# A change to a kernel

A Trainium2 kernel in raw Bass. Each change is traced through the code before it is run; then its result is given, and at the end why.

## The inputs

From the reference program:

~~~python
kernel_name = 'mk_seq_preln_d4_jaxref_r8_b746d8'
~~~

The reference program's inputs, by name, type and shape:

~~~text
L0_attn_x: float32 [8, 512, 128]
L0_attn_ln_gamma: float32 [128]
L0_attn_ln_beta: float32 [128]
L0_attn_w_qkv: float32 [128, 384]
L0_attn_b_qkv: float32 [384]
L0_attn_w_out: float32 [128, 128]
L0_attn_b_out: float32 [128]
L0_ffn_Wg: float32 [16, 128]
L0_ffn_bias_corr: float32 [16]
L0_ffn_W1: float32 [16, 64, 128]
L0_ffn_W2: float32 [16, 128, 64]
L0_ffn_Ws1: float32 [128, 128]
L0_ffn_Ws2: float32 [128, 128]
L1_attn_Wq: float32 [128, 128]
L1_attn_bq: float32 [128]
L1_attn_Wk: float32 [128, 128]
L1_attn_bk: float32 [128]
L1_attn_Wv: float32 [128, 128]
L1_attn_bv: float32 [128]
L1_attn_Wp: float32 [128, 128]
L1_attn_bp: float32 [128]
L1_ffn_Wqkv: float32 [384, 128]
L1_ffn_bqkv: float32 [384]
L1_ffn_Wo: float32 [128, 128]
L1_ffn_bo: float32 [128]
L1_ffn_g1: float32 [128]
L1_ffn_be1: float32 [128]
L1_ffn_g2: float32 [128]
L1_ffn_be2: float32 [128]
L1_ffn_Wg: float32 [8, 128]
L1_ffn_W1: float32 [8, 128, 512]
L1_ffn_b1: float32 [8, 512]
L1_ffn_W2: float32 [8, 512, 128]
L1_ffn_b2: float32 [8, 128]
L2_attn_W_in: float32 [128, 512]
L2_attn_conv_w: float32 [256, 4]
L2_attn_conv_b: float32 [256]
L2_attn_W_x: float32 [256, 33]
L2_attn_w_dt: float32 [256]
L2_attn_b_dt: float32 [256]
L2_attn_A_log: float32 [256, 16]
L2_attn_D: float32 [256]
L2_attn_W_out: float32 [256, 128]
L2_ffn_gate_w: float32 [8, 128]
L2_ffn_expert_bias: float32 [8]
L2_ffn_w_up: float32 [8, 512, 128]
L2_ffn_w_down: float32 [8, 128, 512]
L3_attn_Wq: float32 [128, 128]
L3_attn_bq: float32 [128]
L3_attn_Wk: float32 [128, 128]
L3_attn_bk: float32 [128]
L3_attn_Wv: float32 [128, 128]
L3_attn_bv: float32 [128]
L3_attn_Wo: float32 [128, 128]
L3_ffn_Wr: float32 [8, 128]
L3_ffn_A: float32 [8, 64, 128]
L3_ffn_Bw: float32 [8, 128, 64]
~~~

## The kernel

This version passes the check below. Parts that the changes do not touch are left out, as marked.

~~~python
from contextlib import ExitStack
import concourse.bass as bass
import numpy as np
from concourse import mybir
F32 = mybir.dt.float32
BF16, I32 = mybir.dt.bfloat16, mybir.dt.int32
ALU = mybir.AluOpType
ACT = mybir.ActivationFunctionType
AX = mybir.AxisListType
P = 128
B, T, C = 8, 512, 128
NT = T // P
H, HD = 16, 8
GH = 4
NG = H // GH
TERMS = [(0, 0), (1, 0), (2, 0), (0, 1), (1, 1), (0, 2)]
KT = len(TERMS) * HD
TOP_HALF = -65536
NEG = -3.0e10
# ... lines 20 to 27 stand in the diff
E8, FF, NF = 8, 512, 4
SB, SH, SD = 8, 4, 32
DI, DS, DC = 256, 16, 4
# ... lines 31 to 40 left out
PACK_C = [("win", 512), ("convw", 8), ("convb", 2), ("wxd", 256), ("wxb", 256), ("wxc", 256),
          ("wdt", 2), ("bdt", 2), ("alog", 32), ("dcol", 2), ("wout", 256), ("gw", 8), ("eb", 8),
          ("wup", 4096), ("wdn", 4096), ("wq3", 128), ("wk3", 128), ("wv3", 128), ("wo3", 128),
# ... lines 44 to 50 stand in the diff
    def __init__(self, tensor, pack):
        self.tensor, self.at, o = tensor, {}, 0
        for name, n in pack:
            self.at[name] = (o, n)
# ... lines 55 to 58 left out
class Chain:
    def __init__(self, sem):
        self.sem, self.n = sem, 0
    def __call__(self, eng, instruction):
        self.n += 1
        instruction.then_inc(self.sem, 1)
        eng.wait_ge(self.sem, self.n)
# ... lines 66 to 68 left out
        self.named, self.order = {}, {}
# ... lines 70 to 90 left out
def take_turns(programs):
    due = [[next(p), n, p] for n, p in enumerate(programs)]
    while due:
        first = min(due, key=lambda d: (d[0], d[1]))
# ... lines 95 to 100 left out
def build(nc, x, pa, pb, pc, pk, pkb, b2, sel_y, out):
    top = ExitStack()
    with top:
        def sb(ctx, name, shape, dt=F32):
            return ctx.enter_context(nc.sbuf_tensor(name, shape, dt))
# ... lines 106 to 109 left out
        kb = Pieces(sb(top, "kb", [P, width(PACK_KB)], BF16), PACK_KB)
        ident, identb = kc("ident"), kb("identb")
# ... lines 112 to 145 left out
        def run_lanes(lanes):
            with nc.Block() as block:
                @block.vector
                def _(dve):
                    take_turns(lanes("vector", dve))
                @block.gpsimd
                def _(gp):
                    take_turns(lanes("gpsimd", gp))
                @block.scalar
                def _(act):
                    take_turns(lanes("scalar", act))
                @block.sync
                def _(sp):
                    take_turns(lanes("sync", sp))
                @block.tensor
                def _(pe):
# ... lines 162 to 164 left out
        def run(streams_stages):
            with nc.Block() as block:
# ... lines 167 to 169 left out
                def _(dve):
                    take_turns(programs("vector", dve))
                @block.gpsimd
                def _(gp):
                    take_turns(programs("gpsimd", gp))
                @block.scalar
                def _(act):
                    take_turns(programs("scalar", act))
                @block.sync
                def _(sp):
                    take_turns(programs("sync", sp))
                @block.tensor
                def _(pe):
# ... lines 183 to 185 left out
        def chain_of(stages, first):
            def program(name, eng):
                start = first
                for stage, length, entry in stages:
                    yield start
                    if entry is not None and (name != "sync" or "sync" in stage):
                        eng.wait_ge(*entry)
# ... lines 193 to 214 left out
        def norm_gpsimd(st, gp, t=0.0):
# ... lines 216 to 224 left out
        def tiles(bank):
            return bank.rearrange("p (t c) -> p t c", t=NT)
        def attention(st, tag, src, wq, wk, wv, wo, bq, bk, bv, bo, scale, causal, corners, swapped,
# ... lines 228 to 230 left out
            res, base, hT, h = buf["x"], buf["base"], buf["hT"], buf["h"]
            MAXB, VALB = bank[:, 0, :], bank[:, 3, :]
            room = Room(st)
            stacked = room([P, 2, H * T // 2])
            Qs, Ks = (stacked[:, i].bitcast(BF16).rearrange("p (h t) -> p h t", h=H) for i in range(2))
# ... lines 236 to 253 left out
            def max_at(g, u):
                return M0 + g * PERIOD + u * U
# ... lines 256 to 259 left out
            def vector(dve):
# ... lines 261 to 302 left out
                for g in range(NG + 1):
                    for u in range(16):
                        if g < NG:
                            yield max_at(g, u) + 0.2
                            dve.wait_ge(S("max_scored"), 16 * g + u + 1)
# ... lines 308 to 331 left out
                dve.tensor_tensor(res[:, :, :], base[:, :, :], tiles(bank[:, 1, :]), ALU.add).then_inc(S("done"), 1)
            def gpsimd(gp):
# ... lines 334 to 345 left out
                gp.memset(stacked[:, 1], 0.0).then_inc(S("cleared"), 1)
                yield 9.0
                chain(gp, gp.memset(vaug, 0.0))
                gp.memset(vaug[:, :, :, HD:HD + 1], 1.0).then_inc(S("vaug_set"), 2)
                yield 14.0
                gp.wait_ge(*S.once("normed"))
                frm = res
                if double:
                    chain(gp, gp.tensor_tensor(base[:, :, :], res[:, :, :], src[:, :, :], ALU.add))
                    frm = base
# ... lines 356 to 361 left out
            def scalar(act):
# ... lines 363 to 367 left out
                for g in range(NG):
                    for u in range(16):
                        yield score_at(g, u) + 0.2
                        n, kt = 16 * g + u, u // GH
                        if n >= 8 and n % 4 == 0:
                            act.wait_ge(S("av_done"), n // 4 - 1)
                        act.wait_ge(S("scored"), n + 1)
                        act.activation(prob[:, kt % 2, u % GH, first_query[kt]:T], bank[:, 1 + n % 2, first_query[kt]:T],
                                       ACT.Exp, scale=scale).then_inc(S("exped"), 1)
# ... lines 377 to 380 left out
                    act.activation(oT, VALB, ACT.Copy).then_inc(S("av_taken"), 1)
            def sync(sp):
# ... lines 383 to 385 left out
                for i in range(3):
                    yield t + 10.0 + 2 * i
                    sp.wait_ge(S("parts_ready"), i + 1)
                    sp.dma_start(scratch[i].rearrange("q p t -> p q t"), parts[:, i]).then_inc(S("parts_stored"), 16)
                    yield t + 12.0 + 2 * i
                    sp.wait_ge(S("parts_stored"), 16 * (i + 1))
                    n, first = 3 - i, (0, 3, 5)[i]
                    if i == 0:
                        sp.wait_ge(S("cleared"), 1)
                    sp.dma_start(Ks[first * HD:(first + n) * HD, :, :].rearrange("p h t -> p (h t)"),
                                 of_part(scratch[i:i + 1, 1]).broadcast_to([n, HD, H * T])).then_inc(S("grouped"), 16)
                    n, first = i + 1, (5, 3, 0)[i]
                    sp.dma_start(Qs[first * HD:(first + n) * HD, :, :].rearrange("p h t -> p (h t)"),
                                 of_part(scratch[0:n, 0])).then_inc(S("grouped"), 16)
                sp.dma_start(Ks[KT:KT + 1, :, :], kb("ones", H)).then_inc(S("grouped"), 16)
                for g in range(NG):
                    yield max_at(g, 16) + 0.8
                    sp.wait_ge(S("negmax_ready"), g + 1)
                    sp.dma_start(Qs[KT:KT + 1, g * GH:(g + 1) * GH, :], negm[:, g, :]).then_inc(S("negmax_placed"), 16)
            def tensor(pe):
# ... lines 406 to 424 left out
                def max_unit(g, u):
                    n, h, j = 16 * g + u, g * GH + u // NT, u % NT
                    yield max_at(g, u)
                    if n == 0:
                        pe.wait_ge(S("grouped"), 16 * 7)
                        pe.wait_ge(S("qk_taken"), 1 if swapped else 2)
# ... lines 431 to 436 left out
                    to = max_bank(u)
                    masks = []
                    if causal:
                        masks = [(j * P, kb("causal"))]
                    if corners and j == 0:
                        masks = [(T - P, kb("cornB"))]
                    if corners and j == NT - 1:
                        masks = [(0, kb("cornA"))]
# ... lines 445 to 448 left out
                    m.then_inc(S("max_scored"), 1)
                def score_unit(g, u):
                    n, kt, head = 16 * g + u, u // GH, g * GH + u % GH
                    q0 = first_query[kt]
                    yield score_at(g, u)
                    if n % 16 == 0:
                        pe.wait_ge(S("negmax_placed"), 16 * (g + 1))
# ... lines 456 to 460 left out
                    masks = []
                    if causal:
                        masks = [(q0, kb("causalT"))]
                    if corners and kt == NT - 1:
                        masks = [(0, kb("cornA"))]
                    if corners and kt == 0:
                        masks = [(T - P, kb("cornB"))]
# ... lines 468 to 471 left out
                    i.then_inc(S("scored"), 1)
                def value_pack(a):
                    g, kt = divmod(a, NT)
# ... lines 475 to 477 left out
                    q0 = first_query[kt]
# ... lines 479 to 483 left out
                def turn_maxima(g):
                    yield max_at(g, 16)
                    pe.wait_ge(S("max_reduced"), 16 * (g + 1))
                    pe.transpose(MAXB[0:16, 0:P], mx[:, g, :], ident).then_inc(S("max_turned"), 1)
# ... lines 488 to 514 left out
                pe.wait_ge(S("o_normed"), NG)
# ... lines 516 to 523 left out
            return program, length, S.once("done")
        def rep(piece):
            return piece.unsqueeze(1).broadcast_to([P, NT, C])
        def attention_all(tag, xres, w, scale, slot, causal=False, swapped=None, double=None, bo=None,
                          load=None, store=None):
            wq, wk, wv, wo, bq, bk, bv = w
# ... lines 530 to 540 stand in the diff
                flat = banks.rearrange("p a b t -> p (a b) t")
                M, Sc, V, G = flat[:, 0:3, :], flat[:, 3:5, :], flat[:, 5:7, :], flat[:, 7, :]
                used = {}
                def S(name):
                    if name not in used:
                        used[name] = pool[len(used)]
                    return used[name]
                links = {"vector": Chain(S("vector_chain")), "gpsimd": Chain(S("gpsimd_chain"))}
                first_query = [P * kt if causal else 0 for kt in range(NT)]
                keys = [P * (j + 1) if causal else T for j in range(NT)]
                NGB = B * NG
                def at(s):
# ... lines 553 to 558 stand in the diff
                    else:
                        eng.wait_ge(S("qk_taken"), 2 * (b + 1))
                order = []
                for g in range(NGB):
                    for m in range(16):
                        order.append((g, m))
                        if g and m == 1:
                            order.append((g - 1, 16))
                order.append((NGB - 1, 16))
# ... lines 568 to 583 stand in the diff
                                              ALU.mult).then_inc(S("max_read"), 1)
                def vector_values(dve):
                    link = links["vector"]
                    for g in range(NGB):
                        b, own = divmod(g, NG)
                        yield at(16 * g + 23.5)
# ... lines 590 to 598 left out
                def vector_batch(dve, b):
# ... lines 600 to 628 left out
                    dve.tensor_tensor(vaug[:, b % 3, :, :, 0:HD],
                                      G.rearrange("p (j h d) -> p j h d", j=NT, h=H),
                                      bv.rearrange("p (h d) -> p h d", h=H).unsqueeze(1).broadcast_to([P, NT, H, HD]),
                                      ALU.add).then_inc(S("v_ready"), 1)
# ... lines 633 to 654 stand in the diff
                    veps, rstd, nmean, again = (small[:, i, :] for i in range(4))
                    yield t + 1.3
                    gp.wait_ge(S("moments"), b + 1)
# ... lines 658 to 660 left out
                    own = rstd
                    if double:
# ... lines 663 to 667 left out
                        own = again
# ... lines 669 to 671 left out
                    for j in range(NT):
                        i = gp.tensor_scalar(h[:, j, :], x[:, j, :], nmean[:, j:j + 1], own[:, j:j + 1], ALU.add, ALU.mult)
                    i.then_inc(S("h_ready"), 1)
                    if swapped:
                        yield t + 15.5
                        gp.wait_ge(S("qk_taken"), 4 * (b + 1))
                        gp.tensor_tensor(q32[:, :, :], q32[:, :, :], ro[:, :, :], ALU.add).then_inc(S("rotated"), 1)
# ... lines 679 to 694 stand in the diff
                        link(gp, i)
                        link(gp, gp.tensor_tensor(own, own, x, ALU.add))
                        i = gp.tensor_tensor(own, own, rep(bo), ALU.add)
                    elif bo is not None:
                        i = gp.tensor_tensor(own, x, rep(bo), ALU.add)
# ... lines 700 to 702 left out
                def scalar_core(act):
                    for g in range(NGB):
                        for u in range(16):
                            n, kt = 16 * g + u, u // GH
# ... lines 707 to 709 left out
                            act.wait_ge(S("scored"), n + 1)
                            act.activation(prob[:, n % 8, first_query[kt]:T], Sc[:, n % 2, first_query[kt]:T],
                                           ACT.Exp, scale=scale).then_inc(S("exped"), 1)
                def scalar_maxima(act):
                    for k, (g, m) in enumerate(order):
                        if m < 16:
                            continue
# ... lines 717 to 726 stand in the diff
                        act.wait_ge(S("av_done"), 4 * (g + 1))
                        if g:
                            act.wait_ge(S("o_turned"), g)
                        act.activation(oT[:, :], V[:, g % 2, :], ACT.Copy).then_inc(S("av_taken"), 1)
                def scalar_batch(act, b):
# ... lines 732 to 736 left out
                    if double:
                        act.activation(hT[:, :], G, ACT.Identity, bias=double[1],
                                       scale=double[0]).then_inc(S("hT_ready"), 1)
                    else:
                        act.activation(hT[:, :], G, ACT.Copy).then_inc(S("hT_ready"), 1)
                    if swapped:
# ... lines 743 to 756 stand in the diff
                            i.then_inc(S("qk_taken"), 1)
                    yield t + (21.5 if swapped else 16.0)
                    act.wait_ge(S("rest_ready"), b + 1)
                    act.activation(parts[:, 1], r32[:, :, :], ACT.Copy).then_inc(S("mid_ready"), 1)
                    yield at(64 * b + 75)
# ... lines 762 to 764 left out
                    act.activation(hT2[:, :], V[:, 1, :], ACT.Copy).then_inc(S("oT_ready"), 1)
                def sync_set(sp):
                    yield 0.0
# ... lines 768 to 797 stand in the diff
                        sp.dma_start(store[:, b, :, :], xres[:, b, :, :]).then_inc(S("x_stored"), 16)
# ... lines 799 to 837 stand in the diff
                        pe.wait_ge(S("exped"), 4 * (a + 1))
                        if kt == 0:
                            if g % NG == 0:
                                pe.wait_ge(S("v_ready"), b + 1)
                            if g >= 2:
                                pe.wait_ge(S("o_normed"), g - 1)
                            if g % NG == 1 and b:
                                pe.wait_ge(S("done"), b)
                        q0 = first_query[kt]
                        for hl in range(GH):
                            i = pe.matmul(V[32 * hl:32 * hl + 32, g % 2, q0:T], vaug[:, b % 3, kt, g % NG * GH + hl, :],
                                          prob[:, (4 * a + hl) % 8, q0:T], start=kt == 0, stop=kt == NT - 1,
                                          skip_group_check=True)
                        i.then_inc(S("av_done"), 1)
# ... lines 852 to 862 stand in the diff
                            values(a)
                def tensor_values(pe):
                    for g in range(NGB):
                        yield at(16 * g + 22)
# ... lines 867 to 870 left out
                def tensor_batch(pe, b):
# ... lines 872 to 874 left out
                    if b:
                        pe.wait_ge(S("qk_taken"), (4 if swapped else 2) * b)
# ... lines 877 to 902 left out
                    turn(pe, onorm[:, :, :], V[:, 1, :]).then_inc(S("o_back"), 1)
                    yield at(64 * b + 77)
                    pe.wait_ge(S("oT_ready"), b + 1)
                    for j in range(NT):
# ... lines 907 to 913 stand in the diff
                def all_lanes(name, eng):
                    return [lane(eng) for lane in lanes[name]] + [batches[name](eng, b) for b in range(B)]
                run_lanes(all_lanes)
# ... lines 917 to 919 left out
        def rank(st, dve, big, vals, n, ranks, t=NT):
            link = st.chain["vector"]
            shape = [P, t, n, n]
            other, own = vals.unsqueeze(2).broadcast_to(shape), vals.unsqueeze(3).broadcast_to(shape)
# ... lines 924 to 931 left out
        def load_constants(block):
            @block.sync
            def _(sp):
# ... lines 935 to 938 left out
            def _(dve):
# ... lines 940 to 942 left out
            def _(gp):
# ... lines 944 to 947 left out
        def load_weights(pairs):
            def body(block):
                @block.sync
                def _(sp):
# ... lines 952 to 958 left out
        def load_x(st, views):
            def sync(sp):
                yield 0.0
                for own, v in views:
                    sp.dma_start(own, v).then_inc(st.sem("x_loaded"), 16)
            return {"sync": sync}, 3.0, (st.sem("x_loaded"), 16 * len(views))
        def store_x(st, views):
            def sync(sp):
                yield 0.0
                for own, v in views:
                    sp.dma_start(v, own).then_inc(st.sem("x_stored"), 16)
# ... lines 970 to 996 left out
        def moe0(st, wa, tag):
# ... lines 998 to 1006 left out
            def vector(dve):
# ... lines 1008 to 1020 left out
                hi, lo = (gsc[:, i].rearrange("p t g q -> p (t g) q") for i in range(2))
# ... lines 1022 to 1063 left out
                dve.tensor_tensor(x_sb[:, :, :], x_sb[:, :, :], tiles(bank[:, 3, :]), ALU.add).then_inc(S("done"), 1)
# ... lines 1065 to 1070 left out
            def scalar(act):
                yield 7.0
                act.wait_ge(S("logits"), 1)
                act.activation(elog, bank[:, 3, 0:NT * E0].rearrange("p (t e) -> p t e", t=NT), ACT.Exp,
                               scale=-1.0).then_inc(S("exp_logits"), 1)
# ... lines 1076 to 1124 left out
            xres = sb(ctx, "xres", [P, B, NT, C])
# ... lines 1126 to 1348 left out
                dve.tensor_tensor(x_sb[:, :, :], h_sb[:, :, :], base[:, :, :], ALU.add).then_inc(S("done"), 1)
# ... lines 1350 to 1393 left out
        def mamba(st, wc, acoef, sel_sum):
# ... lines 1395 to 1404 left out
            G = room([96, 2, 8, T], BF16)
# ... lines 1406 to 1478 left out
                dve.tensor_tensor(x_sb[:, :, :], x_sb[:, :, :], tiles(bank[:, 0, :]), ALU.add).then_inc(S("done"), 1)
# ... lines 1480 to 1527 left out
            def sync(sp):
                scratch = dt_dram[st.index]
                for i in range(3):
# ... lines 1531 to 1540 left out
                    sp.dma_start(G[32 * i:32 * i + 32, :, :, :].rearrange("l q b t -> l (q b) t"),
                                 scratch[i].rearrange("q (b l) t -> l (q b) t", l=32)).then_inc(S("grouped"), 16)
            def tensor(pe):
# ... lines 1544 to 1560 left out
                pe.wait_ge(S("grouped"), 48)
# ... lines 1562 to 1593 left out
        def moe2(st, wc):
            buf, link = st.buf, st.chain["vector"]
            bank = banks[:, st.index]
            x_sb, y_sb, h_sb, hT, base = buf["x"], buf["y"], buf["h"], buf["hT"], buf["base"]
# ... lines 1598 to 1600 left out
            parts = experts(st, S, 12.0, 7.4, ACT.Gelu, wc("wup"), wc("wdn"), None, lg[:, 5], acc, hbuf, "centred")
# ... lines 1602 to 1613 left out
            def vector(dve):
# ... lines 1615 to 1644 left out
                dve.tensor_tensor(x_sb[:, :, :], h_sb[:, :, :], base[:, :, :], ALU.add).then_inc(S("done"), 1)
# ... lines 1646 to 1650 left out
            def gpsimd(gp):
# ... lines 1652 to 1654 left out
                gp.tensor_tensor(base[:, :, :], x_sb[:, :, :], y_sb[:, :, :], ALU.add).then_inc(S("base_ready"), 1)
# ... lines 1656 to 1658 left out
        def lora3(st, wc):
            buf, link = st.buf, st.chain["vector"]
            bank = banks[:, st.index]
            x_sb, y_sb, hT, base = buf["x"], buf["y"], buf["hT"], buf["base"]
# ... lines 1663 to 1665 left out
            def vector(dve):
# ... lines 1667 to 1671 left out
                dve.tensor_copy(cls, hT[:, 0:1].broadcast_to([P, P])).then_inc(S("hT_ready"), 1)
# ... lines 1673 to 1685 left out
                pair = gt[:, 5].rearrange("p (c two) -> p c two", two=2)
                dve.tensor_copy(gt[0:64, 7, 0:4], pair[0:64, :, 0])
                dve.tensor_copy(gt[64:128, 7, 0:4], pair[64:128, :, 1]).then_inc(S("gates_ready"), 1)
# ... lines 1689 to 1691 left out
                dve.tensor_tensor(x_sb[:, :, :], base[:, :, :], tiles(bank[:, 2, :]), ALU.add).then_inc(S("done"), 1)
            def gpsimd(gp):
# ... lines 1694 to 1696 left out
                gp.tensor_tensor(base[:, :, :], x_sb[:, :, :], y_sb[:, :, :], ALU.add).then_inc(S("base_ready"), 1)
            def scalar(act):
# ... lines 1699 to 1701 left out
                for c in range(4):
# ... lines 1703 to 1706 left out
                    act.activation(mid[:, c, :], bank[:, c % 2, :], ACT.Copy, scale=gt[:, 7, c:c + 1]).then_inc(S("mid_ready"), 1)
# ... lines 1708 to 1728 left out
        with ExitStack() as ctx:
# ... lines 1730 to 1735 left out
            def decay_rates(block):
                @block.scalar
                def _(act):
                    act.activation(acoef[:, :], wc("alog"), ACT.Exp).then_inc(load_sem, 1)
                @block.vector
                def _(dve):
# ... lines 1742 to 1746 left out
            def plan_c(st, n):
                own, b = st.buf["x"][:, :, :], bass.ds(n, 1)
# ... lines 1749 to 1752 left out
                yield attention(st, "a3_", st.buf["y"], wc("wq3"), wc("wk3"), wc("wv3"), wc("wo3"),
                                c3[:, 0:1], c3[:, 1:2], wc("bv3"), None, float(HD) ** -0.5, False, True,
                                None, None, False)
# ... lines 1756 to 1761 stand in the diff
    sel16 = np.zeros((P, 8, P), np.float32)
    for e in range(E0):
        sel16[[e, e + E0, e + 2 * E0], e // 2, (e % 2) * 64:(e % 2 + 1) * 64] = 1
    sel_y = np.zeros((P, 4, 32), np.float32)
# ... lines 1766 to 1770 left out
    causal = np.where(p[None, :] > p[:, None], NEG, 0.0)
    corner_a, corner_b = np.zeros((P, P)), np.zeros((P, P))
    corner_a[P - 1, 0] = NEG
    corner_b[0, P - 1] = NEG
    same = np.where(p[None, :] % 16 == p[:, None] % 16, 0.0, NEG)
    sel_g = np.zeros((P, 4, P))
    for part in range(3):
        for j in range(4):
# ... lines 1779 to 1785 stand in the diff
    cos = np.cos(angle)[rows // 2].astype(np.float32)
    sin = (np.sin(angle)[rows // 2] * np.where(rows % 2 == 0, -1.0, 1.0)[:, None]).astype(np.float32)
    return np.concatenate([ident, tri16], 1), kb, sel_y.reshape(P, P), cos, sin
def kernel(**inputs):
# ... lines 1790 to 1792 left out
    def row(v):
        return np.broadcast_to(v.reshape(1, -1), (P, v.size))
    def packed(pieces, pack):
        for (name, n) in pack:
            assert pieces[name].shape == (P, n), (name, pieces[name].shape)
        return np.ascontiguousarray(np.concatenate([pieces[name] for name, _ in pack], 1))
# ... lines 1799 to 1819 stand in the diff
        "wq": wqkv[0:128].T, "wk": wqkv[128:256].T, "wv": wqkv[256:384].T, "wo": a["L1_ffn_Wo"].T,
        "cols": np.stack([bqkv[0:128], bqkv[128:256]], 1), "bv": row(bqkv[256:384]), "bo": row(a["L1_ffn_bo"]),
        "g1": row(a["L1_ffn_g1"]), "be1": row(a["L1_ffn_be1"]), "g2": row(a["L1_ffn_g2"]),
        "be2": row(a["L1_ffn_be2"]), "wg": a["L1_ffn_Wg"].T,
        "b1": a["L1_ffn_b1"].reshape(32, 128).T,
# ... lines 1825 to 1855 left out
~~~

## The check

Each version is built for the chip and then run in the instruction-level simulator with its race detector on. The run must end, and the outputs must be finite and agree with the reference within bounds. A version can fail by a data race, a semaphore race, a deadlock, NaN or inf, wrong values, a read of memory that it has not written, or a refusal by the build. The simulator fills memory that was never written with NaN and refuses most reads of bytes that still belong to an earlier tile. The race detector takes semaphore waits and drains, with what follows from them, as order. Queue order serves between TensorE's matmuls and transposes, except in the row-tile case below; on another engine it does not order a compute instruction's write after an earlier compute instruction's read, whatever the distance. It also counts as data races, when nothing orders them, two engines on one PSUM bank and 32-partition quadrant, reads included; two matmuls from different row tiles of one tiling mode into one bank and quadrant; and two Pool instructions in which different Q7 cores both read or both write the same 16 partitions, the cores being counted from each operand's start partition. A wait on an engine's compute instruction covers its earlier compute instructions. Most reads of SBUF or PSUM bytes last written under another tensor's name are refused, padding included.

## Change 1, to the kernel above

~~~diff
--- before.py
+++ after.py
@@ -20,8 +20,9 @@
 EPS = 1e-5
 OFFSET_A, OFFSET_C = 11.0, 11.0
 DEPTH = 28
-LEAD_IN = 92
-LAST = P - 1
+LEAD_IN = 110
+HALF = P // 2
+LAST = HALF - 1
 LOG1P = [0.999999969882, -0.499994931336, 0.33319096488, -0.248429790329, 0.191059928245,
          -0.13663213965, 0.0782255570325, -0.0295049865433, 0.00523262925133]
 E0, I0 = 16, 64
@@ -44,7 +45,9 @@
           ("cols3", 2), ("bv3", 128), ("wr3", 8), ("a3", 512), ("b3", 512)]
 PACK_K = [("ident", 128), ("tri16", 256)]
 PACK_KB = [("identb", 128), ("causal", 128), ("causalT", 128), ("cornA", 128), ("cornB", 128),
-           ("block", 512), ("selG", 512), ("ones", 512), ("sel16", 1024)]
+           ("block", 512), ("selG", 512), ("ones", 512), ("sel16", 1024),
+           ("maxL0", 128), ("maxL1", 128), ("scoreL0", 128), ("scoreL1", 128),
+           ("maxR0", 64), ("maxR1", 64), ("scoreR0", 64), ("scoreR1", 64)]
 def width(pack):
     return sum(n for _, n in pack)
 class Pieces:
@@ -530,11 +533,11 @@
             with ExitStack() as ctx:
                 def room(name, shape, dt=F32):
                     return sb(ctx, tag + name, shape, dt)
-                Qs, Ks = room("Qs", [P, 2, H, T], BF16), room("Ks", [P, 2, H, T], BF16)
+                Qs, Ks = room("Qs", [P, 4, H // 2, T], BF16), room("Ks", [P, 4, H // 2, T], BF16)
                 vaug, prob = room("vaug", [P, 3, NT, H, 32]), room("prob", [P, 8, T])
                 q32, r32, ro = room("q32", [P, 2, T]), room("r32", [P, 2, T]), room("ro", [P, 2, T])
                 parts = room("parts", [P, 3, 2, T], BF16)
-                h, base = room("h", [P, NT, C]), room("base", [P, 2, NT, C])
+                h, base = room("h", [P, NT, C]), room("base", [P, 3, NT, C])
                 hT, hT2, oT, onorm = room("hT", [P, T]), room("hT2", [P, T]), room("oT", [P, T]), room("onorm", [P, NT, C])
                 stats, mom, small = room("stats", [P, NT, 6]), room("mom", [P, NT, 2]), room("small", [P, 8, NT])
                 mx, negm, rden = room("mx", [P, 2, 16]), room("negm", [16, 2, P], BF16), room("rden", [P, 2, NT, GH])
@@ -553,6 +556,8 @@
                     return 60.0 + s * slot
                 def begin(b):
                     return at(64 * b - LEAD_IN)
+                def tri_table(name, lo):
+                    return kb(name)[lo:lo + HALF, :]
                 def wait_high(eng, b):
                     if swapped:
                         eng.wait_ge(S("high_ready"), b + 1)
@@ -568,16 +573,17 @@
                 def max_at(g, m):
                     return at(16 * (g + 1) + 1 - DEPTH) + 0.1 if m == 16 else at(16 * g + m - DEPTH)
                 def max_of(g, m):
-                    return 4 * (g % NG) + m // NT, m % NT
+                    par, pair, j = (m + 1) % 2, m // 8, m // 2 % NT
+                    return par, 2 * (g % NG) + pair, j, par * 8 + pair * NT + j
                 def vector_core(dve):
                     for k, (g, m) in enumerate(order):
                         yield max_at(g, m) + 0.35
                         if m == 16 and g >= 2:
-                            dve.wait_ge(S("negmax_placed"), 16 * (g - 1))
+                            dve.wait_ge(S("negmax_placed"), 32 * (g - 1))
                         dve.wait_ge(S("max_scored"), k + 1)
                         if m < 16:
-                            j = m % NT
-                            dve.tensor_reduce(mx[:, g % 2, m:m + 1], M[:, k % 3, 0:keys[j]], AX.X,
+                            _, _, j, col = max_of(g, m)
+                            dve.tensor_reduce(mx[:, g % 2, col:col + 1], M[:, k % 3, 0:keys[j]], AX.X,
                                               ALU.max).then_inc(S("max_read"), 1)
                         else:
                             dve.tensor_scalar(negm[:, g % 2, :], M[0:16, k % 3, 0:P], -1.0, None,
@@ -633,22 +639,18 @@
                     yield at(64 * b + 79.5)
                     dve.wait_ge(S("base_ready"), b + 1)
                     dve.wait_ge(S("out_projected"), b + 1)
-                    dve.tensor_tensor(xres[:, b, :, :], base[:, b % 2, :, :], tiles(V[:, 1, :]),
+                    dve.tensor_tensor(xres[:, b, :, :], base[:, b % 3, :, :], tiles(V[:, 1, :]),
                                       ALU.add).then_inc(S("done"), 1)
-                def scalar_set(act):
-                    yield 0.0
-                    act.activation(Ks[:, 0, :, :], kb("ones").unsqueeze(1).broadcast_to([P, H, T]),
-                                   ACT.Copy, scale=0.0).then_inc(S("Ks_cleared_0"), 1)
                 def vector_set(dve):
-                    yield begin(0) + 0.5
-                    dve.memset(Qs[:, 0, :, :], 0.0).then_inc(S("Qs_cleared_0"), 1)
+                    for n in range(4):
+                        yield begin(0) + (0.5 if n < 2 else 21.0)
+                        dve.memset(Qs[:, n, :, :], 0.0).then_inc(S("cleared"), 1)
+                        dve.memset(Ks[:, n, :, :], 1.0).then_inc(S("cleared"), 1)
                 def gpsimd_set(gp):
                     for n in range(3):
                         yield begin(0) + (6.0 if n == 0 else 25.0)
                         links["gpsimd"](gp, gp.memset(vaug[:, n, :, :, :], 0.0))
                         gp.memset(vaug[:, n, :, :, HD:HD + 1], 1.0).then_inc(S("vaug_set"), 1)
-                    gp.memset(Qs[:, 1, :, :], 0.0).then_inc(S("Qs_cleared_1"), 1)
-                    gp.memset(Ks[:, 1, :, :], 0.0).then_inc(S("Ks_cleared_1"), 1)
                 def gpsimd_batch(gp, b):
                     t, link = begin(b), links["gpsimd"]
                     x = xres[:, b]
@@ -679,16 +681,16 @@
                     yield t + (19.0 if swapped else 13.5)
                     wait_high(gp, b)
                     if b:
-                        gp.wait_ge(S("grouped"), 192 * b)
+                        gp.wait_ge(S("grouped"), 384 * b)
                     gp.tensor_tensor(r32[:, :, :], q32[:, :, :], parts[:, 0], ALU.subtract).then_inc(S("rest_ready"), 1)
                     yield t + (22.5 if swapped else 17.0)
                     gp.wait_ge(S("rest_ready"), b + 1)
                     gp.wait_ge(S("mid_ready"), b + 1)
                     gp.tensor_tensor(parts[:, 2], r32[:, :, :], parts[:, 1], ALU.subtract).then_inc(S("low_ready"), 1)
                     yield t + (25.0 if swapped else 19.5)
-                    if b >= 2:
-                        gp.wait_ge(S("done"), b - 1)
-                    own = base[:, b % 2]
+                    if b >= 3:
+                        gp.wait_ge(S("done"), b - 2)
+                    own = base[:, b % 3]
                     if double:
                         for j in range(NT):
                             i = gp.tensor_scalar(own[:, j, :], x[:, j, :], nmean[:, j:j + 1], rstd[:, j:j + 1], ALU.add, ALU.mult)
@@ -717,10 +719,12 @@
                         yield max_at(g, m) + 1.6
                         act.wait_ge(S("max_read"), k + 1)
                         if g:
-                            act.wait_ge(S("negmax_placed"), 16 * g)
-                        own = GH * (g % NG)
-                        act.dma_start(Qs[LAST:P, g // NG % 2, own:own + GH, :],
-                                      negm[:, g % 2, :]).then_inc(S("negmax_placed"), 16)
+                            act.wait_ge(S("negmax_placed"), 32 * g)
+                        own = 2 * (g % NG)
+                        for par in range(2):
+                            at_row = HALF * par + LAST
+                            act.dma_start(Qs[at_row:at_row + 1, g // NG % 4, own:own + 2, :],
+                                          negm[8 * par:8 * par + 8, g % 2, :]).then_inc(S("negmax_placed"), 16)
                 def scalar_values(act):
                     for g in range(NGB):
                         yield at(16 * g + 20.5)
@@ -743,14 +747,14 @@
                         yield t + 18.0
                         act.wait_ge(S("rotated"), b + 1)
                         if b:
-                            act.wait_ge(S("grouped"), 192 * b)
+                            act.wait_ge(S("grouped"), 384 * b)
                         act.activation(parts[:, 0], q32[:, :, :], ACT.Copy).then_inc(S("high_ready"), 1)
                     else:
                         for n, bias in enumerate((bq, bk)):
                             yield t + 10.5 + 2.0 * n
                             act.wait_ge(S("qk_projected"), 2 * b + n + 1)
                             if n == 0 and b:
-                                act.wait_ge(S("grouped"), 192 * b)
+                                act.wait_ge(S("grouped"), 384 * b)
                                 act.wait_ge(S("rest_ready"), b)
                             act.activation(q32[:, n, :], G, ACT.Identity, bias=bias)
                             i = act.activation(parts[:, 0, n, :], G, ACT.Identity, bias=bias)
@@ -768,30 +772,31 @@
                     if load is not None:
                         for b in range(B):
                             sp.dma_start(xres[:, b, :, :], load[:, b, :, :]).then_inc(S("x_loaded_%d" % b), 16)
-                    for n in range(2):
-                        sp.wait_ge(S("Ks_cleared_%d" % n), 1)
-                        sp.dma_start(Ks[LAST:P, n, :, :], kb("ones", H)).then_inc(S("ones_set"), 16)
-                    sp.wait_ge(S("ones_set"), 32)
                 def sync_batch(sp, b):
-                    t = begin(b)
+                    t, sent = begin(b), 0
                     for i in range(3):
-                        yield max(t + (19.0 + 3.0 * i if swapped else 13.6 + 3.6 * i), at(64 * b - 63 + 2 * i))
+                        yield t + (19.0 + 4.0 * i if swapped else 13.6 + 4.0 * i)
                         if i == 0:
                             wait_high(sp, b)
-                            sp.wait_ge(S("Ks_cleared_%d" % (b % 2)), 1)
-                            sp.wait_ge(S("Qs_cleared_%d" % (b % 2)), 1)
+                            sp.wait_ge(S("cleared"), 2 * min(b + 1, 4))
                             if b:
-                                sp.wait_ge(S("grouped"), 192 * b)
-                            if b >= 2:
-                                sp.wait_ge(S("scored"), 64 * (b - 1))
+                                sp.wait_ge(S("grouped"), 384 * b)
+                            if b >= 4:
+                                sp.wait_ge(S("scored"), 64 * (b - 3))
                         else:
                             sp.wait_ge(S(("mid_ready", "low_ready")[i - 1]), b + 1)
                         for term, (q_part, k_part) in enumerate(TERMS):
-                            at_term = slice(term * HD, (term + 1) * HD)
-                            if k_part == i:
-                                sp.dma_start(Ks[at_term, b % 2, :, :], parts[:, i, 1, :]).then_inc(S("grouped"), 16)
-                            if q_part == i:
-                                sp.dma_start(Qs[at_term, b % 2, :, :], parts[:, i, 0, :]).then_inc(S("grouped"), 16)
+                            for stacked, own, n in ((Ks, k_part, 1), (Qs, q_part, 0)):
+                                if own != i:
+                                    continue
+                                yield t + (19.0 + 4.0 * i if swapped else 13.6 + 4.0 * i) + 0.1 * sent
+                                for par in range(2):
+                                    to, frm = HALF * par + term * HD, HALF * par
+                                    sent += 1
+                                    if sent > 4:
+                                        sp.wait_ge(S("grouped"), 384 * b + 16 * (sent - 4))
+                                    sp.dma_start(stacked[to:to + HD, b % 4, :, :],
+                                                 parts[frm:frm + HALF, i, n, :]).then_inc(S("grouped"), 16)
                     if store is not None:
                         yield at(64 * b + 81)
                         sp.wait_ge(S("done"), b + 1)
@@ -799,39 +804,51 @@
                         if b == B - 1:
                             sp.wait_ge(S("x_stored"), 16 * B)
                 def tensor_core(pe):
+                    def turn_maxima(k):
+                        g, _ = order[k]
+                        pe.wait_ge(S("max_read"), k if g == NGB - 1 else k - 2)
+                        pe.transpose(M[0:16, k % 3, 0:P], mx[:, g % 2, :], ident).then_inc(S("max_scored"), 1)
                     def maxima(k):
                         g, m = order[k]
                         b = g // NG
+                        if g % NG == 0 and m == 0:
+                            pe.wait_ge(S("grouped"), 384 * (b + 1))
                         if k >= 3:
                             pe.wait_ge(S("max_read"), k - 2)
-                        if m == 16:
-                            pe.wait_ge(S("max_read"), k if g == NGB - 1 else k - 2)
-                            pe.transpose(M[0:16, k % 3, 0:P], mx[:, g % 2, :], ident).then_inc(S("max_scored"), 1)
-                            return
-                        if g % NG == 0 and m == 0:
-                            pe.wait_ge(S("grouped"), 192 * (b + 1))
-                            pe.wait_ge(S("ones_set"), 32)
-                        head, j = max_of(g, m)
-                        masks = [(j * P, kb("causal"))] if causal else []
-                        i = pe.matmul(M[:, k % 3, 0:keys[j]], Qs[0:LAST, b % 2, head, j * P:(j + 1) * P],
-                                      Ks[0:LAST, b % 2, head, 0:keys[j]], start=True, stop=not masks)
-                        for c, mask in masks:
-                            i = pe.matmul(M[:, k % 3, c:c + P], identb, mask, start=False, stop=True)
-                        i.then_inc(S("max_scored"), 1)
+                        par, pair, j, _ = max_of(g, m)
+                        lo = HALF * par
+                        i = pe.matmul(M[:, k % 3, 0:keys[j]], Qs[lo:lo + LAST, b % 4, pair, j * P:(j + 1) * P],
+                                      Ks[lo:lo + LAST, b % 4, pair, 0:keys[j]], start=True, stop=not causal)
+                        if not causal:
+                            i.then_inc(S("max_scored"), 1)
+                    def mask_maxima(k):
+                        g, m = order[k]
+                        par, _, j, _ = max_of(g, m)
+                        lo, q = HALF * par, j * P
+                        pe.matmul(M[:, k % 3, q:q + HALF], tri_table("maxL0", lo), tri_table("maxR0", lo),
+                                  start=False, stop=False)
+                        pe.matmul(M[:, k % 3, q + HALF:q + P], tri_table("maxL1", lo), tri_table("maxR1", lo),
+                                  start=False, stop=True).then_inc(S("max_scored"), 1)
                     def score(n):
                         g, u = divmod(n, 16)
-                        b, kt, head = g // NG, u // GH, 4 * (g % NG) + u % GH
+                        b, kt, hl = g // NG, u // GH, u % GH
                         if u == 0:
-                            pe.wait_ge(S("negmax_placed"), 16 * (g + 1))
+                            pe.wait_ge(S("negmax_placed"), 32 * (g + 1))
                         if n >= 2:
                             pe.wait_ge(S("exped"), n - 1)
+                        lo, pair = HALF * (hl % 2), 2 * (g % NG) + hl // 2
                         q0 = first_query[kt]
-                        masks = [(q0, kb("causalT"))] if causal else []
-                        i = pe.matmul(Sc[:, n % 2, q0:T], Ks[:, b % 2, head, kt * P:(kt + 1) * P],
-                                      Qs[:, b % 2, head, q0:T], start=True, stop=not masks)
-                        for c, mask in masks:
-                            i = pe.matmul(Sc[:, n % 2, c:c + P], identb, mask, start=False, stop=True)
-                        i.then_inc(S("scored"), 1)
+                        i = pe.matmul(Sc[:, n % 2, q0:T], Ks[lo:lo + HALF, b % 4, pair, kt * P:(kt + 1) * P],
+                                      Qs[lo:lo + HALF, b % 4, pair, q0:T], start=True, stop=not causal)
+                        if not causal:
+                            i.then_inc(S("scored"), 1)
+                    def mask_score(n):
+                        u = n % 16
+                        lo, q0 = HALF * (u % 2), first_query[u // GH]
+                        pe.matmul(Sc[:, n % 2, q0:q0 + HALF], tri_table("scoreL0", lo), tri_table("scoreR0", lo),
+                                  start=False, stop=False)
+                        pe.matmul(Sc[:, n % 2, q0 + HALF:q0 + P], tri_table("scoreL1", lo), tri_table("scoreR1", lo),
+                                  start=False, stop=True).then_inc(S("scored"), 1)
                     def values(a):
                         g, kt = divmod(a, NT)
                         b = g // NG
@@ -852,11 +869,19 @@
                     k = 0
                     for s in range(-DEPTH, 64 * B + 8):
                         yield at(s)
-                        while k < len(order) and max_at(*order[k]) < at(s + 1) - 0.01:
+                        first = k
+                        if k < len(order) and order[k][1] < 16 and max_at(*order[k]) < at(s + 1) - 0.01:
                             maxima(k)
                             k += 1
                         if 0 <= s < 64 * B:
                             score(s)
+                        if causal and k > first:
+                            mask_maxima(first)
+                        if causal and 0 <= s < 64 * B:
+                            mask_score(s)
+                        if k < len(order) and order[k][1] == 16 and max_at(*order[k]) < at(s + 1) - 0.01:
+                            turn_maxima(k)
+                            k += 1
                         a, r = divmod(s - 5, 4)
                         if 0 <= a < 16 * B and r == 0:
                             yield at(s) + 0.1
@@ -907,7 +932,7 @@
                         i = pe.matmul(V[:, 1, j * P:(j + 1) * P], hT2[:, j * P:(j + 1) * P], wo, start=True, stop=True)
                     i.then_inc(S("out_projected"), 1)
                 lanes = {"vector": [vector_set, vector_core, vector_values], "gpsimd": [gpsimd_set],
-                         "scalar": [scalar_set, scalar_core, scalar_maxima, scalar_values], "sync": [sync_set],
+                         "scalar": [scalar_core, scalar_maxima, scalar_values], "sync": [sync_set],
                          "tensor": [tensor_core, tensor_values]}
                 batches = {"vector": vector_batch, "gpsimd": gpsimd_batch, "scalar": scalar_batch,
                            "sync": sync_batch, "tensor": tensor_batch}
@@ -1756,6 +1781,22 @@
                 yield lora3(st, wc)
                 yield store_x(st, [(own, out_b[:, b, :, :])])
             together(plan_c, B // 2, OFFSET_C)
+def triangles():
+    n = P // 2
+    r = np.arange(n)
+    later = np.where(r[None, :] > r[:, None], NEG, 0.0)
+    left = {name: np.zeros((n, P)) for name in ("maxL0", "maxL1", "scoreL0", "scoreL1")}
+    right = {"maxR0": later.copy(), "maxR1": later.copy(), "scoreR0": later.T.copy(), "scoreR1": later.T.copy()}
+    left["maxL0"][r, r] = 1
+    left["maxL1"][r[:-1], n + r[:-1]] = 1
+    left["maxL1"][n - 1, :n] = 1
+    right["maxR1"][n - 1] = NEG
+    left["scoreL0"][r[1:], r[1:]] = 1
+    left["scoreL0"][0, n:] = 1
+    right["scoreR0"][0] = NEG
+    left["scoreL1"][r, n + r] = 1
+    table = np.concatenate([*left.values(), *right.values()], 1)
+    return np.concatenate([table, table], 0)
 def fixed_tables():
     ident = np.eye(P, dtype=np.float32)
     tri16 = np.tile((np.arange(16)[None, :] < np.arange(16)[:, None]).astype(np.float32).reshape(1, 256), (P, 1))
@@ -1779,7 +1820,7 @@
             for l in range(GD):
                 sel_g[part * 32 + j * GD + l, j, l::GD] = 1
     kb = np.concatenate([ident, causal, causal.T, corner_a, corner_b, np.tile(same, (1, 4)),
-                         sel_g.reshape(P, -1), np.ones((P, 512)), sel16.reshape(P, -1)], 1).astype(np.float32)
+                         sel_g.reshape(P, -1), np.ones((P, 512)), sel16.reshape(P, -1), triangles()], 1).astype(np.float32)
     theta = np.power(np.float32(10000.0), (2.0 * np.arange(HD // 2) / HD).astype(np.float32)).astype(np.float32)
     angle = (np.arange(T, dtype=np.float32)[None, :] * theta[:, None]).astype(np.float32).astype(np.float64)
     rows = np.arange(P) % HD
@@ -1799,21 +1840,22 @@
     tables, tables_b, sel_y, cos, sin = fixed_tables()
     wqkv0, bqkv0 = a["L0_attn_w_qkv"], a["L0_attn_b_qkv"]
     order = np.arange(P).reshape(H, HD).T.reshape(-1)
-    swap = order ^ 1
+    pairs = np.arange(P).reshape(H // 2, 2, HD).transpose(1, 2, 0).reshape(-1)
+    swap = pairs ^ 1
     pa = {
-        "wq0": wqkv0[:, 0:128][:, order], "wk0": wqkv0[:, 128:256][:, order], "wv0": wqkv0[:, 256:384], "wo0": a["L0_attn_w_out"],
+        "wq0": wqkv0[:, 0:128][:, pairs], "wk0": wqkv0[:, 128:256][:, pairs], "wv0": wqkv0[:, 256:384], "wo0": a["L0_attn_w_out"],
         "bv0": row(bqkv0[256:384]), "bo0": row(a["L0_attn_b_out"]),
-        "cols0": np.stack([a["L0_attn_ln_gamma"], a["L0_attn_ln_beta"], bqkv0[0:128][order],
-                           bqkv0[128:256][order]], 1),
+        "cols0": np.stack([a["L0_attn_ln_gamma"], a["L0_attn_ln_beta"], bqkv0[0:128][pairs],
+                           bqkv0[128:256][pairs]], 1),
         "wg0": a["L0_ffn_Wg"].T, "bc0": row(a["L0_ffn_bias_corr"]),
         "w1_0": a["L0_ffn_W1"].reshape(1024, 128).T, "ws1_0": a["L0_ffn_Ws1"].T,
         "w2_0": a["L0_ffn_W2"].transpose(0, 2, 1).reshape(8, 128, 128).transpose(1, 0, 2).reshape(128, 1024),
         "ws2_0": a["L0_ffn_Ws2"].T,
-        "wq1": a["L1_attn_Wq"][order].T, "wk1": a["L1_attn_Wk"][order].T, "wv1": a["L1_attn_Wv"].T, "wp1": a["L1_attn_Wp"].T,
+        "wq1": a["L1_attn_Wq"][pairs].T, "wk1": a["L1_attn_Wk"][pairs].T, "wv1": a["L1_attn_Wv"].T, "wp1": a["L1_attn_Wp"].T,
         "wqs1": a["L1_attn_Wq"][swap].T, "wks1": a["L1_attn_Wk"][swap].T,
         "bv1": row(a["L1_attn_bv"]), "bp1": row(a["L1_attn_bp"]),
-        "cols1": np.stack([a["L1_attn_bq"][order], a["L1_attn_bk"][order], a["L1_attn_bq"][swap], a["L1_attn_bk"][swap]], 1),
-        "cos1": cos[order], "sin1": sin[order],
+        "cols1": np.stack([a["L1_attn_bq"][pairs], a["L1_attn_bk"][pairs], a["L1_attn_bq"][swap], a["L1_attn_bk"][swap]], 1),
+        "cos1": cos[pairs], "sin1": sin[pairs],
     }
     wqkv, bqkv = a["L1_ffn_Wqkv"], a["L1_ffn_bqkv"]
     pb = {
~~~

### Trace

1. Diff in order.
- `LEAD_IN` 92→110; `LAST` 127→63; `HALF`=64.
- `PACK_KB` gains eight triangle tables, 768 columns.
- `Qs`/`Ks` become `[P, 4, 8, T]`; `base` gets 3 slots.
- `tri_table`; `max_of` returns parity, pair, j, column; `negmax_placed` counts 32 per group.
- `scalar_set`, the gpsimd memsets and `ones_set` go; `vector_set` clears all slots under `cleared`.
- `grouped` is 384 per batch; `base` waits on `done` b-2.
- Two negmax DMAs per group on the act queue.
- `sync_batch` issues 24 DMAs with a running wait on `grouped`.
- PE work is split into `maxima`, `mask_maxima`, `score`, `mask_score` and `turn_maxima`.
- `triangles()`, the `pairs` order and new weight permutations.

2. Tables. The left tables are 4×128 and the right ones 4×64: 768 columns, in `PACK_KB` order, stacked twice to 128 rows. `maxL0.T @ maxR0` puts NEG at key > query inside the first 64×64 block and 0 for queries 64..127. `maxL1` row 63 selects the all-NEG row for queries 0..63, and query 127 gets 0, as it should. For scores, row 0 of `scoreR0` is otherwise zero and is reused to mask keys 64..127 for queries 0..63. Both halves are correct.

3. Layout. `pairs` places head 2·pair+par, dim d at partition 64·par+8·d+pair. The DMA from `parts[frm:frm+HALF]` (64 rows of 512) to 8 rows of `[8,512]` puts d on the row and pair in the row. The score for hl uses `lo = 64*(hl%2)` and pair `2*(g%NG)+hl//2`, which is head 4(g%NG)+hl, the head that `values` uses. `swap = pairs ^ 1` flips d only, and cos and sin follow `pairs`. Correct.

4. Spare rows. TERMS fill rows 0..47 of each half. Rows 48..62 hold Qs 0 and Ks 1, product 0. Row 63 holds -max in Qs and 1 in Ks. `maxima` reads 63 rows, `score` 64. Every byte is written by `vector_set` before sync passes `cleared`: b=0 needs 2 (slot 0's Qs and Ks), b=3 needs 8. Only vector increments it. The removed `ones_set` is replaced by the memset of 1.0.

5. Maxima columns: m=0 gives par 1, pair 0, j 0, col 8; m=7 gives par 0, j 3, col 3; m=15 gives par 0, pair 1, j 3, col 7. All 16 columns are distinct. Rows 8·par..+8 of `negm` unfold to `[2,512]` as (pair, j, q). Correct.

6. Is `negmax_placed` ambiguous? Before group g's two DMAs, act waits `32 * g`, which is everything sent so far. PE waits 32(g+1), vector 32(g-1). No further DMA can be in flight when a threshold is reached, so each value has one meaning. Closed.

7. Row tiles in one PSUM bank? At slot s, m has the parity of s since DEPTH=28 is even, so maxima use row half (s+1)%2 and scores s%2. They write banks of M and Sc respectively, and each mask uses its unit's own half. Reuse of M's bank k%3 waits `max_read` k-2, reuse of Sc waits `exped` n-1. The transpose of (g,16) at k has (g,15) at k-3, covered by `max_read` k-2; the final one waits k. Closed.

8. Reuse of Qs/Ks slot b%4: at b=4 sync waits `scored` 64, all scores of batch 0. The negmax write to row 63 follows through `grouped`, PE, `max_scored`, vector and `max_read`. `base[b%3]` at b=3 waits `done` 1, batch 0. Does a cycle form? That `done` is due near slot 79.5, the wait after begin(3)=82. PE at u==0 of group g needs (g,16), issued at slot 16g-11. No cycle in the printed lines.

9. Space: `base` grows 2 KiB and kb 1.5 KiB; Qs and Ks keep their size. The total cannot be formed from the printed lines.

10. The running wait in `sync_batch`. Per batch there are 6 terms × 2 tensors × 2 halves = 24 DMAs, 384 in all, so the totals agree. Inside the loop, though:
`if sent > 4: sp.wait_ge(S("grouped"), 384 * b + 16 * (sent - 4))`.
For b=0, i=0, Ks terms with k_part 0 are (0,0), (1,0), (2,0) and Qs terms with q_part 0 are three: 12 DMAs. The first four go out with no wait, each adding 16 to `grouped`. At the fifth, sent=5 and the wait is for 16. Which DMA supplies it? Any of the four in flight may finish first, or parts of several.

11. Does the queue give the order? The Trainium skill's page on DMA bandwidth and descriptors says completion is not FIFO per issuing engine, and that two DMAs in flight on one semaphore let a partial threshold pass on the other's increments. With 8 destination partitions and 64 source partitions the DMA uses few engines, and the rest of its 16 is written at once. So value 16 has no single producer. At sent=6 the wait is 32 with five issued, and so on to sent=24 with 320. The waits recur in each batch.

12. Does data depend on it? Consumers wait 384(b+1), a full total, and parts reuse waits 384·b; the destinations are disjoint. Values are therefore safe, but the check counts a wait that different increments can meet as a fault by itself. Elsewhere the printed code has full totals or one semaphore per load (`x_loaded_%d`, `x_stored` at 16·B, `parts_stored` with one in flight). The old loop had no wait inside a batch on outstanding `grouped` DMAs.

13. Weighing. Values, masks, layout, slot reuse and banks hold in the printed lines. The throttle on `grouped` is met in batch 0, at the fifth regrouping DMA, on every schedule where the four are unordered. The forecast is a semaphore race there; the remaining doubt is whether the detector treats DMAs of one queue as completing in order.

Verdict before the run: it fails with a semaphore race (chance of passing: 32 in 100).

### Result

The version failed with a semaphore race.

~~~text
SemaphoreRace: SP (I-3330) waits for semaphore $132 signal_31 >= 16, which can be met by SP (I-3325) (incremented it to 16) and also by SP (I-3328) (incremented it to 64): on hardware the wait may pass after either.
~~~

## Trying a fix

Steps 10 to 12 found this fault. `signal_31` at 16 is the wait at `sent` 5 on `grouped`; I-3325 and I-3328 are two of the four DMAs in flight. A repair needs a threshold counting everything sent so far, which also keeps the limit of four in flight.

~~~diff
--- before.py
+++ after.py
@@ -794,6 +794,6 @@
                                     to, frm = HALF * par + term * HD, HALF * par
                                     sent += 1
-                                    if sent > 4:
-                                        sp.wait_ge(S("grouped"), 384 * b + 16 * (sent - 4))
+                                    if sent > 4 and sent % 4 == 1:
+                                        sp.wait_ge(S("grouped"), 384 * b + 16 * (sent - 1))
                                     sp.dma_start(stacked[to:to + HD, b % 4, :, :],
                                                  parts[frm:frm + HALF, i, n, :]).then_inc(S("grouped"), 16)
~~~

The waits fall at `sent` 5, 9, 13, 17 and 21, for 64 to 320 above `384 * b`, each the total issued before it. Uncounted increments come after the wait. The batch still adds 384, and the DMAs waited for need nothing later, so no cycle arises. At most four remain in flight. The first fault may have hidden another, in the interleaved masks or a left-out wait; the printed lines show none, which favours a pass. Chance of passing: 77 in 100.

The patched version passed the check.

The pass confirms that full totals on `grouped` remove the race, and that nothing behind it fails the check; the patched version was not run on a chip. The patch cures the fault and keeps at most four DMAs in flight. It gives up the sliding overlap, since each wait drains all four. "A repair needs a threshold counting everything sent so far" is too narrow: one semaphore per DMA in flight would also serve.

## Why change 1 failed

The deciding rule is in the message: a wait may not be met by either of two increments that nothing orders. The Trainium skill's DMA page supports it, as step 11 tells. Before the change `sync_batch` had no wait on `grouped` inside a batch, and every wait on it was for a full multiple of 192.

On a chip the old wait could pass early, so it would not keep the DMAs to four in flight. By the code no data hangs on it: destinations are disjoint, and readers, reuse of `parts` and the next batch wait for full multiples of 384. Harm to values is not expected; not run.

The trace in hindsight. The forecast was right. Steps 10 and 11 decided it, and step 12 rightly kept the data apart from the semaphore.

The result settles step 13's doubt: the detector does not take DMAs issued by SP as completing in order. The patched version keeps the masks, head layout, `negmax_placed` counts, slot reuse and `base` slots of steps 2 to 8, so the check accepts them, along with the space that step 9 left unsummed. Step 8's freedom from cycles was claimed for the printed lines only; the patched version ran to its end.

To carry over. When a change adds a running wait inside a loop of DMAs that share one semaphore, count how many are in flight at each threshold. A threshold below the full total of DMAs that are in flight together has no single producer, even if every reader of the data waits for the full total. A lower threshold is sound where the later DMAs are issued only after it has been reached, as with `negmax_placed` in step 6.
